# A change to a kernel

A Trainium2 kernel in raw Bass. Each change is traced through the code before it is run; then its result is given, and at the end why.

## The inputs

From the reference program:

~~~python
kernel_name = 'mk_macaron_d2_jaxref_r4_5e682b'
~~~

The reference program's inputs, by name, type and shape:

~~~text
L0_attn_x: float32 [2, 1024, 512]
L0_attn_Wq: float32 [512, 512]
L0_attn_bq: float32 [512]
L0_attn_Wk: float32 [128, 512]
L0_attn_bk: float32 [128]
L0_attn_Wv: float32 [128, 512]
L0_attn_bv: float32 [128]
L0_attn_Wo: float32 [512, 512]
L0_attn_bo: float32 [512]
L0_ffn_gate_w: float32 [512, 1536]
L0_ffn_up_w: float32 [512, 1536]
L0_ffn_down_w: float32 [1536, 512]
L0_ffn_gate_scale: float32 [1536]
L0_ffn_up_scale: float32 [1536]
L0_ffn_down_scale: float32 [512]
L1_attn_w_attn: float32 [512, 1536]
L1_attn_w_proj: float32 [512, 512]
L1_ffn_w_gate: float32 [2048, 512]
L1_ffn_w_up: float32 [2048, 512]
L1_ffn_w_down: float32 [512, 2048]
~~~

## The kernel

This version passes the check below. Parts that the changes do not touch are left out, as marked.

~~~python
from collections import defaultdict
from contextlib import ExitStack
import numpy as np
import concourse.bass as bass
from concourse import mybir
F32 = mybir.dt.float32
F32R = mybir.dt.float32r
F16 = mybir.dt.float16
BF16 = mybir.dt.bfloat16
FP8 = mybir.dt.float8e4
ALU = mybir.AluOpType
ACT = mybir.ActivationFunctionType
AX = mybir.AxisListType
P = 128
# ... lines 15 to 19 left out
CH = 512
NC = TOK // CH
CT = CH // P
HEADS, HD = 16, 32
HPG = P // HD
KV0 = 4
VW = HD + 1
HALF = P // 2
EPS = 1e-5
MASKED = -1e30
FP8_TRN_MAX = 240.0
NAN_SCALE = 3.4e38 / 232.0
P_SCALE_LN = float(np.log(1024.0))
HI, LO = 0, 1
THREE = ((HI, HI), (HI, LO), (LO, HI))
STAGES = ("f0", "a0", "f0", "f1", "a1", "f1")
HIDDEN = {"f0": 1536, "f1": 2048}
WIDE = {"f0": 384, "f1": 256}
GROUPS = {n: HIDDEN[n] // WIDE[n] for n in HIDDEN}
MTS = {n: WIDE[n] // P for n in WIDE}
PARTS = {"f0": 1, "f1": 2}
# ... lines 41 to 47 stand in the diff
    return STAGES[s][0] == "f"
def names_of_group(s, g):
    return "qk" if g == 0 or STAGES[s] == "a1" else "q"
class Beside:
    def __init__(self, plan):
        self.plan, self.waiting, self.running, self.every, self.ticks = plan, [], [], 1, 0
    def tick(self, start=True):
        for job in list(self.running):
            self.advance(job)
        self.ticks += 1
        if start and self.waiting and self.ticks % self.every == 0:
            self.start(self.waiting.pop(0))
    def start(self, job):
        self.running.append(job)
        self.advance(job)
    def advance(self, job):
        self.plan += job.pop(0)
        if not job:
            self.running = [j for j in self.running if j is not job]
    def busy(self, job):
        return any(j is job for j in self.waiting + self.running)
    def finish(self, job):
        while self.busy(job):
            self.tick()
    def flush(self):
        while self.waiting or self.running:
            self.tick()
def make_plan():
    plan = []
    norms, weights = Beside(plan), Beside(plan)
    last_norm = {}
    def tick():
        norms.tick()
        weights.tick()
    def norm(s, c):
# ... lines 83 to 85 left out
        norms.waiting += jobs
# ... lines 87 to 103 left out
    def ffn(s):
        kind = STAGES[s]
        groups, mts = GROUPS[kind], MTS[kind]
        plan.append(("begin", s))
        weights.waiting += ffn_weights(s, 0, ("down",))
        pending = None
        def down(g, c):
            for i in range(CT):
                plan.append(("down", s, g, c, i))
                tick()
        for g in range(groups):
            for c in range(NC):
# ... lines 116 to 119 left out
                if c == 1 or c == 0 and g > 0:
                    weights.flush()
                weights.every = 2 if c > 0 else 1
                if c == 1 and g + 1 < groups:
                    weights.waiting += ffn_weights(s, g + 1, ("gate", "up", "down"))
                if g == groups - 1 and s + 1 < len(STAGES):
                    if c == 1:
                        weights.waiting += first_weights(s + 1)
                    if c > 1:
                        norm(s + 1, c - 2)
                for m in range(mts):
                    plan.append(("gu", s, g, c, m))
                    if m > 0:
                        plan.append(("a_lo", s, g, c, m - 1))
                        tick()
                plan.append(("a_lo", s, g, c, mts - 1))
                tick()
                if pending:
                    down(*pending)
                pending = (g, c)
        down(*pending)
        weights.every = 1
        weights.flush()
        norms.flush()
    def attention(s):
        grouped = STAGES[s] == "a0"
# ... lines 146 to 158 stand in the diff
            first.waiting += group_jobs(0)
# ... lines 160 to 168 stand in the diff
            def row_unit(u):
                n, i = divmod(u, ST)
                if n < HEADS:
                    plan.append(("row", s, b, n, (u - AHEAD) % ST))
                    if i == ST - 1:
                        side.start([[], [("m_tp", s, b, n)], [("m_lo", s, b, n)]])
            if grouped:
                for t in range(ST):
                    plan.append(("bias_x", s, b, t))
            side = Beside(plan)
            if grouped:
                side.waiting += [[[("v_chunk", s, b, c)], [("v_turn", s, b, c)],
                                  [("v_out", s, b, c)]] for c in range(2)]
            else:
                side.waiting += [[[("v_tile", s, b, t)], [("v_out", s, b, t)]]
                                 for t in range(ST)]
            tiles, wait = len(side.waiting), 2
            for u in range(-wait, AHEAD):
                side.tick(start=(u + wait) * tiles // (AHEAD + wait)
                          != (u + wait - 1) * tiles // (AHEAD + wait))
                if u >= 0:
                    row_unit(u)
            side.flush()
            units = HPG * ST
            beside = {}
            last = (HPG - 1) * units
            behind = []
            def times_v(n, jt):
                plan.append(("pv", s, b, n, jt))
                if jt == ST - 1:
                    side.start([[], [("take", s, b, n)], [], [], [("y_turn", s, b, n)],
                                [("y_fin", s, b, n)]])
            for u in range(HEADS * ST):
                n, i = divmod(u, ST)
                g, at = divmod(u, units)
                if at == 0 and g + 1 < HPG:
                    beside.update({u + 2 * k: job for k, job in enumerate(group_jobs(g + 1))})
                if at == 20 and g + 2 < HPG:
                    beside.update({u + 2 * k: job for k, job in
                                   enumerate(group_weights(s, b, g + 2))})
                if u == last + 2:
                    jobs = [split(s, "o", b, k) for k in range(KT)]
                    if b + 1 < BATCH:
                        jobs += group_weights(s, b + 1, 0) + group_weights(s, b + 1, 1)
                    else:
                        jobs += first_weights(s + 1)
                    step = (units - 4) // len(jobs)
                    beside.update({u + step * k: job for k, job in enumerate(jobs)})
                side.tick(start=False)
                row_unit(u + AHEAD)
                for z in range(1 if SEQ - i * P <= CH else 2):
# ... lines 220 to 228 stand in the diff
                    for j, when in enumerate((17, 18, 24, 31)):
                        if at == when:
                            for m in ("q" if grouped else "qk"):
                                plan.append(("stack", s, b, m, g + 1, j))
            for unit in behind:
                times_v(*unit)
            side.flush()
            if b + 1 < BATCH:
                beside_o.waiting += [split(s, "v", b + 1, k) for k in range(v_pieces)]
            for half in range(2):
                if b + 1 < BATCH:
                    norm(s, half + 2)
                else:
                    norm(s + 1, half)
            plan.extend([("y_tp", s, b, 0), ("y_tp", s, b, 1)])
            for t in range(ST):
                if t % 2 == 0 and t + 2 < ST:
                    plan.extend([("y_tp", s, b, t + 2), ("y_tp", s, b, t + 3)])
                norms.tick()
                beside_o.tick()
                plan.append(("oproj", s, b, t))
            norms.flush()
    plan += [("x_in", t) for t in range(CT)]
    norm(0, 0)
    weights.waiting += first_weights(0)
    tick()
    plan += [("x_in", t) for t in range(CT, 2 * CT)]
    tick()
    plan += [("x_in", t) for t in range(2 * CT, NT)]
    while weights.waiting or weights.running or norms.waiting or norms.running:
        tick()
    norm(0, 1)
    for s in range(len(STAGES)):
        (ffn if is_ffn(s) else attention)(s)
    return plan
RAISED = {
    "ln_stats": ("ln_bn", "ln_mv", "ln_ve", "ln_rs", "ln_sh"), "ln_norm": ("ln_nm",),
    "ln_tp": ("ln_tp", "ln_hi"), "ln_lo": ("ln_lo",),
# ... lines 267 to 273 stand in the diff
    "key": ("s_k", "exp"), "e_mask": ("e_mask",), "pv": ("pv",), "take": ("y_take",), "y_turn": ("y_turn",),
    "y_fin": ("y_rec", "y_fin"),
    "y_tp": ("y_tp", "y_hi", "y_lo"), "oproj": ("o_proj", "x_add"),
}
def raised(step):
    kind = step[0]
    if kind == "down":
        return ("down", "dso", "x_pool") if STAGES[step[1]] == "f0" else ("down", "x_add")
    if kind == "piece_out":
        return ("rope", "qk_hi", "qk_lo") if STAGES[step[1]] == "a0" else ("qk_hi", "qk_lo")
    return RAISED.get(kind, ())
class Order:
    def __init__(self, plan):
        counts, kinds = defaultdict(int), defaultdict(int)
        self.value, self.place, self.names = {}, {}, set()
        for step in plan:
            for name in raised(step):
                counts[name] += 1
                self.value[name, step] = counts[name]
                self.names.add(name)
            self.place[step] = kinds[step[0]]
            kinds[step[0]] += 1
    def at(self, name, *step):
        return self.value[name, step]
    def nth(self, *step):
        return self.place[step]
def bank_turns(plan):
    banks, earlier, used = {}, {}, {}
    slots, accs, acc_at = list(range(6)), [6, 7], 0
    for step in plan:
        kind = step[0]
        width = 0
        if kind in ("gu",) or kind == "row" and (step[4] + 1) * P > CH:
            width = 2
        elif kind in ("ln_tp", "piece", "v_tile", "v_chunk", "v_turn", "row", "m_tp", "key",
                      "y_turn", "y_tp") or kind == "down" and step[4] >= 2:
            width = 1
        if width:
            age = {bank: n for n, bank in enumerate(slots)}
            first = min(range(6 - width + 1),
                        key=lambda i: max(age[j] for j in range(i, i + width)))
            mine = list(range(first, first + width))
            for bank in mine:
                slots.remove(bank)
                slots.append(bank)
# ... lines 319 to 324 left out
        earlier[step] = [(used[bank], k) for bank, k in
                         ((b, used.get(b) and banks[used[b]].index(b)) for b in mine)
                         if bank in used]
# ... lines 328 to 330 left out
def strip_turns(plan, size):
    place, before, at = {}, {}, defaultdict(int)
    held = defaultdict(list)
    for step in plan:
# ... lines 335 to 340 left out
        at[key] = end = begin + width
        place[unit] = (begin, end)
        over = [u for u, lo, hi in held[key] if lo < end and hi > begin]
        before[unit] = over[-1] if over else None
        held[key] = [(u, lo, hi) for u, lo, hi in held[key] if not (lo < end and hi > begin)]
        held[key].append((unit, begin, end))
# ... lines 347 to 349 left out
        self.engine, self.met = engine, {}
    def wait_ge(self, sem, value):
        if self.met.get(sem.name, 0) < value:
            self.met[sem.name] = value
            self.engine.wait_ge(sem, value)
def build(nc, a, out):
    plan = make_plan()
    order = Order(plan)
    at, nth = order.at, order.nth
    banks, bank_earlier = bank_turns(plan)
    e32_place, e32_before = strip_turns(plan, E32)
    with ExitStack() as ctx:
        def sbuf(scope, name, shape, dt=F32):
            return scope.enter_context(nc.sbuf_tensor(name, shape, dt))
        sem = {n: ctx.enter_context(nc.semaphore(n)) for n in sorted(order.names)}
# ... lines 365 to 367 left out
        stacked = {n: [ctx.enter_context(nc.semaphore(f"{n}_st{j}")) for j in range(HPG)]
# ... lines 369 to 396 left out
        psum = ctx.enter_context(nc.psum_tensor("psum", [P, 8, 512], F32))
        wflat = wmem[:].rearrange("p a b d -> p (a b d)")
        T = {}
        for s, kind in enumerate(STAGES):
            t = T[s] = {}
            with ExitStack() as sc:
# ... lines 403 to 421 left out
                else:
# ... lines 423 to 425 left out
                    t["kst"] = sbuf(sc, f"{tag}kst", [P, HPG, SEQ], F32R)
                    t["qst"] = sbuf(sc, f"{tag}qst", [P, HPG, SEQ], F32R)
# ... lines 428 to 442 left out
                    with ExitStack() as part:
                        t["vw"].append([sbuf(part, f"{tag}vw0{p}", [P, vp, D], F32R)
                                        for p in range(2)])
                    for b in range(BATCH):
                        with ExitStack() as part:
                            t["e32"].append(sbuf(part, f"{tag}e32{b}", [P, E32]))
                            t["masked"].append([sbuf(part, f"{tag}masked{b}{i}", [P, SEQ], BF16)
                                                for i in range(2)])
                            t["ysb"].append([sbuf(part, f"{tag}ysb{b}{i}", [HALF + VW, CH])
                                             for i in range(2)])
                        with ExitStack() as part:
                            if b + 1 < BATCH:
                                t["vw"].append([sbuf(part, f"{tag}vw{b + 1}{p}", [P, vp, D], F32R)
                                                for p in range(2)])
                            t["yT"].append([[sbuf(part, f"{tag}yT{b}{i}{p}", [P, KT, 2, P], F32R)
# ... lines 458 to 464 left out
        def h_read(s, c):
            if not is_ffn(s) and c >= 2:
                return sem["proj"], at("proj", *last_piece(s, 0, HPG - 1, 2 * (c % 2) + 1))
# ... lines 468 to 474 left out
            return sem["proj"], at("proj", *last_piece(s - 1, 1, HPG - 1, 2 * c + 1))
# ... lines 476 to 489 left out
            return sem[name], at(name, "down", s, g - 1, t // CT, t % CT)
        def w_source(s, name, g, i):
            if is_ffn(s):
                return a[name + STAGES[s][1]][g][:, i * D:(i + 1) * D]
            row = {"q": g[1], "k": g[1], "v": i, "o": i}[name] if name in "qk" else i
            return a[name + STAGES[s][1]][row]
# ... lines 496 to 504 left out
        def w_read(s, name, g, i):
            p = s - 1
            if is_ffn(s):
                if g >= 2:
                    read = [(sem["down"], at("down", "down", s, g - 2, NC - 1, CT - 1))]
# ... lines 510 to 515 left out
                    return [(sem["down"], at("down", "down", p, GROUPS[STAGES[p]] - 2, NC - 1,
                                             CT - 1))]
                return [(sem["proj"], at("proj", *last_piece(p, 1, HPG - 1, 3)))]
# ... lines 519 to 524 left out
                read = [(sem["down"], at("down", "down", p, GROUPS[STAGES[p]] - 2, NC - 1,
                                         CT - 1))]
                return read + [(kept[GROUPS["f0"] - 2], 3 * PIECES * 16)] if p == 0 else read
            if name == "v":
                return [(sem["pv"], at("pv", "pv", s, 0, HEADS - 1, ST - 1))] if g else \
                    [x_done(p, NT - 1)]
            last = [("stack", s, g, n, HPG - 1 if n == "q" or STAGES[s] == "a1" else 0, j)
                    for n in "qk" for j in range(HPG)]
            return [stack_in(*step) for step in last]
        def w_ready(s, name, g):
            if is_ffn(s):
                i = KT * WIDE[STAGES[s]] // D - 1
                if s and STAGES[s] == "f0":
                    return back[name][g % 2], PIECES * 16 * (g // 2 + 1)
                if s == 0:
                    return sem["q_out"], at("q_out", "q_b", s, name, g, i)
                return sem["w_lo"], at("w_lo", "w_split", s, name, g, i)
            i = KT - 1 if name == "o" or name == "v" and STAGES[s] == "a1" else 0
            return sem["w_lo"], at("w_lo", "w_split", s, name, g, i)
        stack_count = defaultdict(int)
        stack_value = {}
# ... lines 546 to 552 stand in the diff
        def k_stack(s, b, n):
            g, j = divmod(n, HPG)
            return ("stack", s, b, "k", g if STAGES[s] == "a1" else 0, j)
        raw_steps = [step for step in plan if step[0] == "w_in"]
        q_steps = [step[1:] for step in plan if step[0] == "q8"]
        def q_set_of(piece):
            return T[0]["q_sets"][nth("q8", *piece) % 3]
        def q_before(piece):
            k = nth("q8", *piece)
            return q_steps[k - 3] if k >= 3 else None
        def kept_of(name, g, i):
            return rounded[("gate", "up", "down").index(name), g, i]
        def all_kept(on):
            for g in range(GROUPS["f0"]):
                on.wait_ge(kept[g], 3 * PIECES * 16)
        def raw_read(k):
            piece = raw_steps[k][1:]
            if STAGES[piece[0]] == "f0":
                return [(sem["q_half"], at("q_half", "q8", *piece)),
                        (sem["q_low"], at("q_low", "q8", *piece))]
# ... lines 573 to 576 left out
        def read_by(step, k):
# ... lines 578 to 580 left out
            if kind == "piece":
                name = "rope" if STAGES[step[1]] == "a0" else "qk_lo"
                return sem[name], at(name, "piece_out", *step[1:])
# ... lines 584 to 589 left out
            if kind == "m_tp":
                return sem["m_lo"], at("m_lo", "m_lo", *step[1:])
            name = {"gu": "prod", "row": "row_max", "key": "exp", "v_chunk": "v_bias",
# ... lines 593 to 596 left out
        tmp_steps = [step for step in plan if step[0] in ("ln_norm", "v_chunk") or
                     step[0] == "piece_out" and STAGES[step[1]] == "a0"]
        tmp_place = {step: k for k, step in enumerate(tmp_steps)}
        def tmp_read(k):
            step = tmp_steps[k]
            name, *reader = {"ln_norm": ("ln_tp", "ln_tp"), "v_chunk": ("v_tp", "v_turn"),
                             "piece_out": ("qk_lo", "piece_out")}[step[0]]
# ... lines 604 to 606 left out
        def head_of(s, n):
            g, j = divmod(n, HPG)
            return (HPG * j + g, j, j) if STAGES[s] == "a0" else (n, j, n)
        def last_v(s):
            return (2 if STAGES[s] == "a0" else ST) - 1
        def halves(ps, width):
            return ps[:, 0:1, 0:width] if width <= CH else ps[:, :, 0:width // 2]
        def key_cols(jt):
            width = SEQ - jt * P
# ... lines 616 to 618 left out
        scale = float(1.0 / np.sqrt(np.float32(HD)))
# ... lines 620 to 622 left out
        def tensor_program(pe):
            on = Waits(pe)
            def bank_of(step):
                for before, k in bank_earlier[step]:
                    on.wait_ge(*read_by(before, k))
                first, n = banks[step][0], len(banks[step])
                return psum[:, first:first + n, :]
            def products(out_, terms, done):
                for n, (w, m) in enumerate(terms):
                    ins = pe.matmul(out_, w, m, start=n == 0, stop=n == len(terms) - 1)
                ins.then_inc(done, 1)
            def ln_tp(s, t):
                on.wait_ge(const, CONSTS)
                on.wait_ge(sem["ln_nm"], at("ln_nm", "ln_norm", s, t))
                ps = bank_of(("ln_tp", s, t))
                buf = tmp_of(("ln_norm", s, t))
                for k in range(KT):
                    ins = pe.transpose(ps[:, 0, k * P:(k + 1) * P], buf[:, k * P:(k + 1) * P],
                                       ident[:])
                ins.then_inc(sem["ln_tp"], 1)
            def gu(s, g, c, m):
# ... lines 644 to 646 left out
                ps = bank_of(("gu", s, g, c, m))
                on.wait_ge(sem["ln_lo"], at("ln_lo", "ln_lo", s, c * CT + CT - 1))
                for i, name in enumerate(("gate", "up")):
                    on.wait_ge(*w_ready(s, name, g))
                    views = [q.rearrange("p (k m) -> p k m", k=KT) for q in T[s]["w"][g % 2][i]]
                    products(ps[:, i, :], [(views[wp][:, k, m * P:(m + 1) * P], h[hp][:, k, :])
                                           for k in range(KT) for wp, hp in pairs], sem[name])
            def down(s, g, c, i):
# ... lines 655 to 657 left out
                ps = bank_of(("down", s, g, c, i))
# ... lines 659 to 662 left out
                products(ps[:, 0, :], [(act_[ap][:, m, i * P:(i + 1) * P], wd[wp][:, m, :])
                                       for m in range(mts) for ap, wp in pairs], sem["down"])
            def piece(s, b, n, g, i):
                first = 0 if n == "q" else 2
                cols = slice(i * CH // 2, (i + 1) * CH // 2)
                ps = bank_of(("piece", s, b, n, g, i))
                on.wait_ge(*w_ready(s, n, (b, g)))
                on.wait_ge(sem["ln_lo"], at("ln_lo", "ln_lo", s, (2 * b + i // 2) * CT + CT - 1))
                wv = [wmem[:, g % 2, first + p, :].rearrange("p (k m) -> p k m", k=KT)
                      for p in range(2)]
                products(ps[:, 0, 0:CH // 2], [(wv[wp][:, k, :], hA[hp][:, k, cols])
                                               for k in range(KT) for wp, hp in THREE],
                         sem["proj"])
            def v_tile(s, b, t):
                ps = bank_of(("v_tile", s, b, t))
# ... lines 678 to 680 left out
                products(ps[:, 0, :], [(hA[hp][:, k, t * P:(t + 1) * P], vw[wp][:, k, :])
                                       for k in range(KT) for wp, hp in THREE], sem["v_mm"])
            def v_chunk(s, b, c):
                ps = bank_of(("v_chunk", s, b, c))
                on.wait_ge(*w_ready(s, "v", b))
                on.wait_ge(sem["ln_lo"], at("ln_lo", "ln_lo", s, (2 * b + c) * CT + CT - 1))
                wv = [q[:, 0, :].rearrange("p (k m) -> p k m", k=KT) for q in T[s]["vw"][b]]
                products(ps[:, 0, :], [(wv[wp][:, k, :], hA[hp][:, k, c * CH:(c + 1) * CH])
                                       for k in range(KT) for wp, hp in THREE], sem["v_mm"])
            def v_turn(s, b, c):
                ps = bank_of(("v_turn", s, b, c))
                buf = tmp_of(("v_chunk", s, b, c))
                on.wait_ge(sem["v_bias"], at("v_bias", "v_chunk", s, b, c))
                for i in range(CT):
                    ins = pe.transpose(ps[:, 0, i * P:(i + 1) * P], buf[:, i * P:(i + 1) * P],
                                       ident[:])
                ins.then_inc(sem["v_tp"], 1)
            def row(s, b, n, i):
                q_st, k_st = T[s]["qst"], T[s]["kst"]
                g, j = divmod(n, HPG)
                width = (i + 1) * P
                cols = max(width, 2 * P)
                pieces = 1 if cols <= CH else 2
                ps = bank_of(("row", s, b, n, i))
                on.wait_ge(*stack_in("stack", s, b, "q", g, j))
# ... lines 706 to 713 stand in the diff
                on.wait_ge(sem["row_max"], at("row_max", "row", s, b, n, LAST_ROW))
                pe.transpose(ps[0:ST, 0, 0:P], T[s]["negmax"][n % 2][:],
                             ident[:]).then_inc(sem["m_tp"], 1)
            def key(s, b, n, jt, z):
                q_st, k_st = T[s]["qst"], T[s]["kst"]
                j = n % HPG
                width, cols, pieces, pw = key_cols(jt)
# ... lines 721 to 728 stand in the diff
                v = T[s]["v"]
                begin, end = e32_place[s, b, n, jt]
                e = T[s]["e32"][b][:, begin:end].rearrange("p (t c q) -> p t c q", c=2, q=HALF)
                _, _, pieces, _ = key_cols(jt)
                if jt == 0:
                    bank_of(("pv", s, b, n, jt))
                bank = banks["pv", s, b, n, 0][0]
                on.wait_ge(sem["v_ones"], at("v_ones", "v_ones", s))
                on.wait_ge(sem["v_out"], at("v_out", "v_out", s, b, last_v(s)))
                on.wait_ge(sem["exp"], at("exp", "key", s, b, n, jt, pieces - 1))
                on.wait_ge(sem["e_mask"], at("e_mask", "e_mask", s, b, n, jt))
                for c in range(2):
                    ins = pe.matmul(psum[c * HALF:c * HALF + VW, bank, jt * HALF:CH],
                                    v[:, jt, kv, :], e[:, :, c, :], start=jt == 0,
                                    stop=jt == ST - 1, skip_group_check=True)
                ins.then_inc(sem["pv"], 1)
            def y_turn(s, b, n):
                ysb = T[s]["ysb"][b][n % 2]
                ps = bank_of(("y_turn", s, b, n))
                on.wait_ge(sem["y_take"], at("y_take", "take", s, b, n))
                for i in range(CT):
                    ins = pe.transpose(ps[:, 0, i * P:i * P + HALF + VW],
                                       ysb[:, i * P:(i + 1) * P],
                                       ident[0:HALF + VW, 0:HALF + VW])
                ins.then_inc(sem["y_turn"], 1)
            def y_tp(s, b, t):
                y = T[s]["y"]
                ps = bank_of(("y_tp", s, b, t))
                on.wait_ge(sem["y_fin"], at("y_fin", "y_fin", s, b, HEADS - 1))
                for k in range(KT):
                    ins = pe.transpose(ps[:, 0, k * P:(k + 1) * P], y[:, t, k * P:(k + 1) * P],
                                       ident[:])
                ins.then_inc(sem["y_tp"], 1)
            def oproj(s, b, t):
                yt, o_w = T[s]["yT"][b][t // 2 % 2], T[s]["o_w"]
                ps = bank_of(("oproj", s, b, t))
                on.wait_ge(sem["y_lo"], at("y_lo", "y_tp", s, b, t // 2 * 2 + 1))
                on.wait_ge(*w_ready(s, "o", b))
                products(ps[:, 0, :], [(yt[yp][:, k, t % 2, :], o_w[wp][k]) for k in range(KT)
                                       for wp, yp in THREE], sem["o_proj"])
            steps = {"ln_tp": ln_tp, "gu": gu, "down": down, "piece": piece, "v_tile": v_tile,
                     "v_chunk": v_chunk, "v_turn": v_turn, "row": row, "m_tp": m_tp, "key": key,
# ... lines 771 to 774 left out
        def scalar_program(act):
# ... lines 776 to 788 left out
            def ln_tp(s, t):
                c = t // CT
                first, _ = banks["ln_tp", s, t][0], 0
                src = psum[:, first, :].rearrange("p (k q) -> p k q", k=KT)
# ... lines 793 to 841 left out
                    on.wait_ge(sem["down"], at("down", "down", s, g2, c2, CT - 1))
# ... lines 843 to 845 left out
            def stage_read(s, b, n, g):
                if g > 0:
                    for j in range(HPG):
# ... lines 849 to 851 left out
            def piece_out(s, b, n, g, i):
                cols = slice(i * CH // 2, (i + 1) * CH // 2)
                dst = T[s]["stage"][n][HI][:, cols]
                stage_read(s, b, n, g)
                if STAGES[s] == "a0":
                    buf = tmp_of(("piece_out", s, b, n, g, i))
                    on.wait_ge(sem["rope"], at("rope", "piece_out", s, b, n, g, i))
                    act.activation(dst, buf[:, 0:CH // 2], ACT.Copy).then_inc(sem["qk_hi"], 1)
                else:
                    src = psum[:, banks["piece", s, b, n, g, i][0], 0:CH // 2]
                    on.wait_ge(sem["proj"], at("proj", "piece", s, b, n, g, i))
                    act.activation(dst, src, ACT.Copy,
# ... lines 864 to 872 left out
            def v_out(s, b, t):
# ... lines 874 to 877 left out
                src = psum[:, banks[fill][0], :].rearrange("p (t h d) -> p t h d", h=kv, d=HD)
# ... lines 879 to 881 left out
                act.activation(T[s]["v"][:, tiles, :, 0:HD], src,
                               ACT.Copy).then_inc(sem["v_out"], 1)
            def m_tp(s, b, n):
                src = psum[0:ST, banks["m_tp", s, b, n][0], 0:P]
                k = nth("m_tp", s, b, n)
                if k >= 2 and n >= 2:
                    on.wait_ge(m_in[n % 2], 32 * (nth("m_lo", s, b, n) // 2))
                on.wait_ge(sem["m_tp"], at("m_tp", "m_tp", s, b, n))
                act.activation(T[s]["mrow"][n % 2][HI][:], src, ACT.Copy).then_inc(sem["m_hi"], 1)
            def key(s, b, n, jt, z):
                width, cols, pieces, pw = key_cols(jt)
                skip = cols - width
                begin_, _ = e32_place[s, b, n, jt]
                src = psum[:, banks["key", s, b, n, jt, z][0], skip:pw]
                before = e32_before[s, b, n, jt]
# ... lines 897 to 900 left out
                on.wait_ge(sem["s_k"], at("s_k", "key", s, b, n, jt, z))
                act.activation(T[s]["e32"][b][:, begin_ + z * pw:begin_ + (z + 1) * pw - skip],
# ... lines 903 to 921 left out
            steps = {"begin": begin, "ln_tp": ln_tp, "w_split": w_split, "q8": q8_, "q_a": q_a,
                     "gu": gu, "ln_norm": ln_norm, "piece_out": piece_out, "v_chunk": v_chunk, "v_out": v_out, "m_tp": m_tp,
# ... lines 924 to 927 left out
        def vector_program(dve):
# ... lines 929 to 995 left out
                    on.wait_ge(sem["down"], at("down", "down", s, g2, c2, CT - 1))
                hi, lo = [q[:, m, :] for q in t["a"][n % 2]]
                on.wait_ge(sem["a_hi"], at("a_hi", "gu", s, g, c, m))
                dve.tensor_tensor(lo, t["prod"][k % 2][:], hi.bitcast(F32),
                                  ALU.subtract).then_inc(sem["a_lo"], 1)
            def down(s, g, c, i):
                step = ("down", s, g, c, i)
                t, tile = T[s], c * CT + i
                src = psum[:, banks[step][0], :]
                if STAGES[s] == "f0":
                    k = nth(*step)
                    before = [b for b in plan_downs[s] if nth(*b) == k - 2]
                    for b in before:
                        on.wait_ge(sem["x_pool"], at("x_pool", *b))
                    on.wait_ge(scales_in, 48 * (1 + (s > 0)))
                    on.wait_ge(sem["down"], at("down", *step))
                    dve.scalar_tensor_tensor(t["dso"][k % 2][:], src, 0.5, t["ds"][:], ALU.mult,
                                             ALU.mult).then_inc(sem["dso"], 1)
                else:
                    on.wait_ge(*x_before(s, g, tile))
                    on.wait_ge(sem["down"], at("down", *step))
# ... lines 1017 to 1029 stand in the diff
                        on.wait_ge(*stack_in("stack", s, b, n, g - 1, j))
                elif b > 0:
                    on.wait_ge(sem["o_proj"], at("o_proj", "oproj", s, b - 1, ST - 1))
            def piece_out(s, b, n, g, i):
                t = T[s]
                step = ("piece_out", s, b, n, g, i)
                cols = slice(i * CH // 2, (i + 1) * CH // 2)
                src = psum[:, banks["piece", s, b, n, g, i][0], 0:CH // 2]
                hi, lo = [q[:, cols] for q in t["stage"][n]]
                if STAGES[s] == "a0":
                    k = tmp_place[step]
                    buf = tmp[k % 2]
                    col = t["bcol"][:, g:g + 1] if n == "q" else t["bcol"][:, 4:5]
                    on.wait_ge(*tmp_read(k - 2))
                    on.wait_ge(bias_in, 6 * 16)
                    on.wait_ge(sem["proj"], at("proj", "piece", s, b, n, g, i))
                    dve.scalar_tensor_tensor(buf[:, 0:CH // 2], src, col, t["rope"][n][:, cols],
                                             ALU.add, ALU.mult).then_inc(sem["rope"], 1)
                    stage_read(s, b, n, g)
                    on.wait_ge(sem["qk_hi"], at("qk_hi", *step))
                    dve.tensor_tensor(lo, buf[:, 0:CH // 2], hi.bitcast(F32),
# ... lines 1051 to 1060 left out
            def row(s, b, n, i):
                step = ("row", s, b, n, i)
                first, k = banks[step][0], len(banks[step])
# ... lines 1064 to 1067 left out
                scores = halves(psum[:, first:first + k, :], width)
# ... lines 1069 to 1077 left out
            def m_lo(s, b, n):
                hi, lo = T[s]["mrow"][n % 2]
                on.wait_ge(sem["m_hi"], at("m_hi", "m_tp", s, b, n))
                if n >= 2:
                    on.wait_ge(m_in[n % 2], 32 * (nth("m_lo", s, b, n) // 2))
                dve.tensor_tensor(lo[:], psum[0:ST, banks["m_tp", s, b, n][0], 0:P],
                                  hi[:].bitcast(F32), ALU.subtract).then_inc(sem["m_lo"], 1)
            def y_fin(s, b, n):
                head, _, _ = head_of(s, n)
# ... lines 1087 to 1091 left out
                dve.reciprocal(rden[:].unsqueeze(3),
                               src[:, :, :, HD:VW]).then_inc(sem["y_rec"], 1)
# ... lines 1094 to 1096 left out
                dve.tensor_tensor(y[:, :, :, head * HD:(head + 1) * HD], src[:, :, :, 0:HD],
                                  rden[:].unsqueeze(3).to_broadcast([P, CT, 2, HD]),
                                  ALU.mult).then_inc(sem["y_fin"], 1)
            def y_tp(s, b, t):
                src = psum[:, banks["y_tp", s, b, t][0], :].rearrange(
                    "p (k t q) -> p k t q", k=KT, t=2)
                half = slice(t % 2 * HALF, (t % 2 + 1) * HALF)
                hi, lo = [q[:, :, :, half] for q in T[s]["yT"][b][t // 2 % 2]]
                if t >= 4:
                    on.wait_ge(sem["o_proj"], at("o_proj", "oproj", s, b, t // 2 * 2 - 3))
                on.wait_ge(sem["y_hi"], at("y_hi", "y_tp", s, b, t))
                dve.tensor_tensor(lo, src, hi.bitcast(F32),
                                  ALU.subtract).then_inc(sem["y_lo"], 1)
            def oproj(s, b, t):
                tile = b * ST + t
                src = psum[:, banks["oproj", s, b, t][0], :]
                if STAGES[s] == "a0":
                    on.wait_ge(sem["x_pool"], at("x_pool", "bias_x", s, b, t))
                else:
                    on.wait_ge(*x_done(s - 1, tile))
                on.wait_ge(sem["o_proj"], at("o_proj", "oproj", s, b, t))
                dve.tensor_tensor(x[:, tile, :], src, x[:, tile, :],
# ... lines 1119 to 1125 stand in the diff
                    steps[kind](*where)
        def gpsimd_program(pool):
            on = Waits(pool)
            pool.memset(ident[:], 0.0).then_inc(const, 1)
            pool.memset(mask_q[:], 0.0).then_inc(const, 1)
            pool.memset(minus_half[:], -0.5).then_inc(const, 1)
            pool.memset(p_scale[:], P_SCALE_LN).then_inc(const, 1)
            pool.memset(minus_max[:], -FP8_TRN_MAX).then_inc(const, 1)
            pool.wait_ge(const, 5)
            pool.affine_select(out=ident[:], in_=ident[:], compare_op=ALU.not_equal, fill=1.0,
                               base=0, pattern=[[-1, P]],
                               channel_multiplier=1).then_inc(const, 1)
            pool.affine_select(out=mask_q[:, SEQ - P:SEQ], in_=mask_q[:, SEQ - P:SEQ],
                               compare_op=ALU.is_ge, fill=MASKED, base=0, pattern=[[-1, P]],
                               channel_multiplier=1).then_inc(const, 1)
            def begin(s):
                if s:
                    on.wait_ge(*x_done(s - 1, NT - 1))
                    all_kept(on)
            def ln_stats(s, t):
# ... lines 1146 to 1151 left out
                                   ALU.pow).then_inc(sem["ln_rs"], 1)
                on.wait_ge(sem["ln_rs"], at("ln_rs", "ln_stats", s, t))
                pool.tensor_scalar(shift[:, t:t + 1], meanvar[:, t, 0:1], rstd[:, t:t + 1], -1.0,
                                   ALU.mult, ALU.mult).then_inc(sem["ln_sh"], 1)
            def w_split(*piece):
                buf, _, _ = raw_of(piece)
                hi, lo = w_place(*piece)
                for free in w_read(*piece):
                    on.wait_ge(*free)
                on.wait_ge(sem["w_hi"], at("w_hi", "w_split", *piece))
                pool.tensor_tensor(lo, buf[:], hi.bitcast(F32),
                                   ALU.subtract).then_inc(sem["w_lo"], 1)
            def down(s, g, c, i):
                if STAGES[s] != "f0":
                    return
                step, tile = ("down", s, g, c, i), c * CT + i
                on.wait_ge(*x_before(s, g, tile))
                on.wait_ge(sem["ln_nm"], at("ln_nm", "ln_norm", s, tile))
                on.wait_ge(sem["dso"], at("dso", *step))
                pool.tensor_tensor(x[:, tile, :], x[:, tile, :], T[s]["dso"][nth(*step) % 2][:],
# ... lines 1172 to 1177 stand in the diff
                on.wait_ge(sem["exp"], at("exp", "key", s, b, n, jt, 0))
                pool.affine_select(out=block, in_=block, compare_op=ALU.is_ge, fill=0.0, base=0,
                                   pattern=[[1, P]],
                                   channel_multiplier=-1).then_inc(sem["e_mask"], 1)
            def bias_x(s, b, t):
                tile = b * ST + t
                on.wait_ge(*x_done(s - 1, tile))
                on.wait_ge(sem["ln_nm"], at("ln_nm", "ln_norm", s, tile))
                on.wait_ge(bias_in, 6 * 16)
# ... lines 1187 to 1193 stand in the diff
                    steps[kind](*where)
        def sync_program(sp):
            on = Waits(sp)
            def begin(s):
                if s:
                    on.wait_ge(*x_done(s - 1, NT - 1))
                    all_kept(on)
                t = T[s]
                if STAGES[s] == "f0":
                    sp.dma_start(t["gs"][:], a["gscale"]).then_inc(scales_in, 16)
                    sp.dma_start(t["us"][:], a["uscale"]).then_inc(scales_in, 16)
                    sp.dma_start(t["ds"][:],
                                 a["dscale"].partition_broadcast(P)).then_inc(scales_in, 16)
                if STAGES[s] == "a0":
                    sp.dma_start(t["rope"]["q"][:], a["rope"][0]).then_inc(bias_in, 16)
                    sp.dma_start(t["rope"]["k"][:], a["rope"][1]).then_inc(bias_in, 16)
                    sp.dma_start(t["bcol"][:, 0:4], a["bq"]).then_inc(bias_in, 16)
                    sp.dma_start(t["bcol"][:, 4:5], a["bk"]).then_inc(bias_in, 16)
                    sp.dma_start(t["bcol"][:, 5:6], a["bv"]).then_inc(bias_in, 16)
                    sp.dma_start(t["bo"][:], a["bo"].partition_broadcast(P)).then_inc(bias_in, 16)
            def x_in_(t):
                sp.dma_start(x[:, t, :], x_rows[t]).then_inc(x_in[t], 16)
            def w_in(*piece):
                buf, landed, _ = raw_of(piece)
                k = nth("w_in", *piece)
                if k >= 2:
                    for free in raw_read(k - 2):
                        on.wait_ge(*free)
                sp.dma_start(buf[:], w_source(*piece)).then_inc(landed, 16)
            def w_keep(s, name, g, i):
                on.wait_ge(sem["q_out"], at("q_out", "q_b", s, name, g, i))
                sp.dma_start(kept_of(name, g, i),
                             w_place(s, name, g, i)[0].bitcast(F32)).then_inc(kept[g], 16)
            def w_back(s, name, g, i):
                for free in w_read(s, name, g, i):
                    on.wait_ge(*free)
                all_kept(on)
                sp.dma_start(w_place(s, name, g, i)[0].bitcast(F32),
                             kept_of(name, g, i)).then_inc(back[name][g % 2], 16)
            def stack(s, b, n, g, j):
                t = T[s]
# ... lines 1235 to 1242 stand in the diff
                    on.wait_ge(sem["s_k"],
                               at("s_k", "key", s, b - 1, (HPG - 1) * HPG + j, ST - 1, 0))
                for r, part in enumerate(order_):
# ... lines 1246 to 1260 stand in the diff
            steps = {"begin": begin, "x_in": x_in_, "w_in": w_in, "w_keep": w_keep,
                     "w_back": w_back, "stack": stack, "m_lo": m_lo}
            for kind, *where in plan:
                if kind in steps:
                    steps[kind](*where)
            for t in range(NT):
                on.wait_ge(*x_done(len(STAGES) - 1, t))
                sp.dma_start(out_rows[t], x[:, t, :]).then_inc(stored, 16)
            sp.wait_ge(stored, 16 * NT)
        with nc.Block() as block:
            block.sync(sync_program)
            block.tensor(tensor_program)
            block.scalar(scalar_program)
            block.vector(vector_program)
            block.gpsimd(gpsimd_program)
def rope_table():
    inv = np.float32(10000.0) ** (np.float32(-2.0) * np.arange(HD // 2, dtype=np.float32)
                                  / np.float32(HD))
    theta = np.arange(SEQ, dtype=np.float32)[:, None] * inv[None, :]
    table = np.tile((np.cos(theta) + np.sin(theta)).T, (2 * HPG, 1)).astype(np.float32)
    return np.stack([table / np.sqrt(np.float32(HD)), table]).astype(np.float32)
def layouts(i):
# ... lines 1283 to 1293 left out
    def regroup(w):
        return w.reshape(*w.shape[:-1], HPG, HPG, HD).swapaxes(-3, -2).reshape(w.shape)
    wa = i["L1_attn_w_attn"]
    return {
# ... lines 1298 to 1305 left out
        "q0": cols(regroup(i["L0_attn_Wq"].T)), "k0": cols(i["L0_attn_Wk"].T),
        "v0": cols(i["L0_attn_Wv"].T), "o0": rows(i["L0_attn_Wo"].T),
        "bq": regroup(i["L0_attn_bq"]).reshape(HPG, P).T, "bk": i["L0_attn_bk"].reshape(P, 1),
# ... lines 1309 to 1324 left out
~~~

## The check

Each version is built for the chip and then run in the instruction-level simulator with its race detector on. The run must end, and the outputs must be finite and agree with the reference within bounds. A version can fail by a data race, a semaphore race, a deadlock, NaN or inf, wrong values, a read of memory that it has not written, or a refusal by the build. The simulator fills memory that was never written with NaN and refuses most reads of bytes that still belong to an earlier tile.

## Change 1, to the kernel above

~~~diff
--- before.py
+++ after.py
@@ -41,7 +41,8 @@
 PIECES = KT * WIDE["f0"] // D
 AHEAD = 12
 FIRST_ROW, LAST_ROW = -AHEAD % ST, (ST - 1 - AHEAD) % ST
-PV_LAG = 3
+PV_BLOCKS, PV_LAG = 4, 2
+STACK = 3 * HD
 E32 = 5632
 CLEAR_UNITS = HPG * ST
 def is_ffn(s):
@@ -146,13 +147,12 @@
         norms.flush()
         plan.append(("begin", s))
         plan.append(("v_ones", s))
+        plan.append(("k_ones", s))
         beside_o = Beside(plan)
         v_pieces = 1 if grouped else KT
         beside_o.waiting += [split(s, "v", 0, k) for k in range(v_pieces)]
         for b in range(BATCH):
-            first, clears = Beside(plan), Beside(plan)
-            if b == 0:
-                clears.waiting += [[[("clear", s, j)]] for j in range(HPG)]
+            first = Beside(plan)
             def group_jobs(g):
                 return [[[("piece", s, b, n, g, i)], [("piece_out", s, b, n, g, i)]]
                         for n in names_of_group(s, g) for i in range(4)]
@@ -160,9 +160,7 @@
             while first.waiting or first.running:
                 first.tick()
                 beside_o.tick()
-                clears.tick()
             beside_o.flush()
-            clears.flush()
             for j in range(HPG):
                 for n in "qk":
                     plan.append(("stack", s, b, n, 0, j))
@@ -220,9 +218,9 @@
                     plan.append(("key", s, b, n, i, z))
                 plan.append(("e_mask", s, b, n, i))
                 behind.append((n, i))
-                if len(behind) > PV_LAG and i % 2 == 1:
-                    times_v(*behind.pop(0))
-                    times_v(*behind.pop(0))
+                if len(behind) == PV_BLOCKS + PV_LAG:
+                    for _ in range(PV_BLOCKS):
+                        times_v(*behind.pop(0))
                 if u in beside:
                     side.start(beside.pop(u))
                 if g + 1 < HPG:
@@ -267,7 +265,7 @@
     "w_split": ("w_hi", "w_lo"), "q8": ("q_half", "q_low"),
     "q_a": ("q_up", "q_down", "q_big"), "q_b": ("q_nan", "q_over", "q_out"),
     "gu": ("gate", "up", "silu", "prod", "a_hi"), "a_lo": ("a_lo",),
-    "clear": ("q_clear", "k_clear", "k_put"), "v_ones": ("v_ones",),
+    "k_ones": ("k_ones",), "v_ones": ("v_ones",),
     "piece": ("proj",), "v_tile": ("v_mm",), "v_chunk": ("v_mm", "v_bias"), "v_turn": ("v_tp",),
     "v_out": ("v_out",), "bias_x": ("x_pool",),
     "row": ("s_q", "row_max"), "m_tp": ("m_tp", "m_hi"), "m_lo": ("m_lo",),
@@ -546,7 +544,7 @@
         for step in plan:
             if step[0] == "stack":
                 n, j = step[3], step[5]
-                stack_count[n, j] += 64 if n == "q" else 48
+                stack_count[n, j] += 48
                 stack_value[step] = stack_count[n, j]
         def stack_in(*step):
             return stacked[step[3]][step[5]], stack_value[step]
@@ -706,8 +704,8 @@
                 on.wait_ge(*stack_in(*k_stack(s, b, n)))
                 pw = cols // pieces
                 for z in range(pieces):
-                    ins = pe.matmul(ps[:, z, 0:pw], q_st[:, j, i * P:(i + 1) * P],
-                                    k_st[:, j, z * pw:(z + 1) * pw], start=True, stop=True)
+                    ins = pe.matmul(ps[:, z, 0:pw], q_st[0:STACK, j, i * P:(i + 1) * P],
+                                    k_st[0:STACK, j, z * pw:(z + 1) * pw], start=True, stop=True)
                 ins.then_inc(sem["s_q"], 1)
             def m_tp(s, b, n):
                 ps = bank_of(("m_tp", s, b, n))
@@ -721,8 +719,9 @@
                 q0 = SEQ - cols
                 ps = bank_of(("key", s, b, n, jt, z))
                 on.wait_ge(m_in[n % 2], 32 * (nth("m_lo", s, b, n) // 2 + 1))
-                pe.matmul(ps[:, 0, 0:pw], k_st[:, j, jt * P:(jt + 1) * P],
-                          q_st[:, j, q0 + z * pw:q0 + (z + 1) * pw], start=True,
+                on.wait_ge(sem["k_ones"], at("k_ones", "k_ones", s))
+                pe.matmul(ps[:, 0, 0:pw], k_st[0:STACK + 2, j, jt * P:(jt + 1) * P],
+                          q_st[0:STACK + 2, j, q0 + z * pw:q0 + (z + 1) * pw], start=True,
                           stop=True).then_inc(sem["s_k"], 1)
             def pv(s, b, n, jt):
                 _, _, kv = head_of(s, n)
@@ -1017,13 +1016,6 @@
                     dve.scalar_tensor_tensor(x[:, tile, :], src, 0.5, x[:, tile, :], ALU.mult,
                                              ALU.add).then_inc(sem["x_add"], 1)
             plan_downs = {s: [p for p in plan if p[:2] == ("down", s)] for s in range(len(STAGES))}
-            def clear(s, j):
-                q_st, k_st = T[s]["qst"], T[s]["kst"]
-                dve.memset(q_st[3 * HD:P, j, :].bitcast(F32), 0.0).then_inc(sem["q_clear"], 1)
-                dve.memset(k_st[3 * HD:P, j, :].bitcast(F32), 0.0).then_inc(sem["k_clear"], 1)
-                on.wait_ge(sem["k_clear"], at("k_clear", "clear", s, j))
-                dve.memset(k_st[3 * HD:3 * HD + 2, j, :].bitcast(F32),
-                           1.0).then_inc(sem["k_put"], 1)
             def stage_read(s, b, n, g):
                 if g > 0:
                     for j in range(HPG):
@@ -1119,7 +1111,7 @@
                                   ALU.add).then_inc(sem["x_add"], 1)
             steps = {"begin": begin, "ln_stats": ln_stats, "ln_lo": ln_lo,
                      "q8": q8_, "q_b": q_b, "gu": gu, "a_lo": a_lo, "down": down,
-                     "clear": clear, "piece_out": piece_out, "row": row, "m_lo": m_lo,
+                     "piece_out": piece_out, "row": row, "m_lo": m_lo,
                      "y_fin": y_fin, "y_tp": y_tp, "oproj": oproj}
             for kind, *where in plan:
                 if kind in steps:
@@ -1172,6 +1164,11 @@
                                    ALU.add).then_inc(sem["x_pool"], 1)
             def v_ones(s):
                 pool.memset(T[s]["v"][:, :, :, HD:VW], 1.0).then_inc(sem["v_ones"], 1)
+            def k_ones(s):
+                on.wait_ge(sem["v_ones"], at("v_ones", "v_ones", s))
+                pool.memset(T[s]["kst"][STACK:STACK + 2, :, :].bitcast(F32),
+                            1.0).then_inc(sem["k_ones"], 1)
+                on.wait_ge(sem["k_ones"], at("k_ones", "k_ones", s))
             def e_mask(s, b, n, jt):
                 begin, _ = e32_place[s, b, n, jt]
                 block = T[s]["e32"][b][:, begin:begin + P]
@@ -1187,7 +1184,7 @@
                 pool.tensor_tensor(x[:, tile, :], x[:, tile, :], T[s]["bo"][:],
                                    ALU.add).then_inc(sem["x_pool"], 1)
             steps = {"begin": begin, "ln_stats": ln_stats, "w_split": w_split,
-                     "down": down, "v_ones": v_ones, "bias_x": bias_x,
+                     "down": down, "v_ones": v_ones, "k_ones": k_ones, "bias_x": bias_x,
                      "e_mask": e_mask}
             for kind, *where in plan:
                 if kind in steps:
@@ -1235,8 +1232,6 @@
                 st = t["qst"] if n == "q" else t["kst"]
                 order_ = (HI, LO, HI) if n == "q" else (HI, HI, LO)
                 on.wait_ge(sem["qk_lo"], at("qk_lo", "piece_out", s, b, n, g, 3))
-                on.wait_ge(sem["q_clear"], at("q_clear", "clear", s, j))
-                on.wait_ge(sem["k_put"], at("k_put", "clear", s, j))
                 if g > 0:
                     on.wait_ge(sem["s_k"], at("s_k", "key", s, b, (g - 1) * HPG + j, ST - 1, 0))
                 elif b > 0:
@@ -1246,15 +1241,11 @@
                     sp.dma_start(st[r * HD:(r + 1) * HD, j, :].bitcast(F32),
                                  t["stage"][n][part][j * HD:(j + 1) * HD, :].bitcast(F32)
                                  ).then_inc(stacked[n][j], 16)
-                if n == "q":
-                    sp.dma_start(st[3 * HD:3 * HD + 2, j, :].bitcast(F32),
-                                 t["kst"][P - 2:P, j, :].bitcast(F32)
-                                 ).then_inc(stacked[n][j], 16)
             def m_lo(s, b, n):
                 t, j = T[s], n % HPG
                 ready = (("m_hi", "m_tp"), ("m_lo", "m_lo"))
                 for p, (name, kind) in enumerate(ready):
-                    dst = t["qst"][3 * HD + p:3 * HD + p + 1, j, :].bitcast(F32)
+                    dst = t["qst"][STACK + p:STACK + p + 1, j, :].bitcast(F32)
                     on.wait_ge(sem[name], at(name, kind, s, b, n))
                     sp.dma_start(dst.rearrange("o (i q) -> o i q", q=P),
                                  t["mrow"][n % 2][p][:].bitcast(F32)).then_inc(m_in[n % 2], 16)
~~~

### Trace

1. Hunks in order.
- `PV_BLOCKS, PV_LAG = 4, 2`, new `STACK = 96`.
- Plan: `("k_ones", s)` follows `("v_ones", s)`; the `clear` jobs, their tick and their flush go.
- `behind` is drained four at a time when it holds six: order of `pv`, and through it `take`, `y_turn`, `y_fin`, `e32` strips, banks.
- `RAISED`: `q_clear`, `k_clear`, `k_put` go, `k_ones` comes.
- `stack_count` is 48 for both names.
- `row` contracts over partitions 0:96; `key` over 0:98, after a wait on `k_ones`.
- VectorE `clear` is removed; GpSimd `k_ones` writes `kst[96:98]`.
- SP `stack` loses two waits and the fourth DMA into `qst[96:98]`; `m_lo` renames `3 * HD` to `STACK`.

2. Sizes. `HPG = 128 // 32 = 4`. The lines for SEQ and ST are left out. The pv output `jt * HALF:CH` holds 64 columns per tile up to 512, and `units = HPG * ST` is tested against `at == 31`, so ST = 8, SEQ = 1024, units = 32. `FIRST_ROW = -12 % 8 = 4`, `LAST_ROW = -5 % 8 = 3`.

3. Stack counts. `stack` now issues three DMAs with `then_inc(stacked[n][j], 16)`: 48 per step for q and for k. `stack_value` for q, j gives 48, 96, 144, 192 in batch 0 of a0, and the count matches the increments at every step.

4. Who writes what `row` reads? Partitions 0:96 of `qst[:, j]` and `kst[:, j]` are the three stack DMAs `st[r * HD:(r + 1) * HD, j, :]`, all SEQ columns. `row` waits on `stack_in("stack", s, b, "q", g, j)` and `stack_in(*k_stack(s, b, n))`. The rows 96:128 that contributed zero before are out of the contraction, so the scores are the same sum.

5. Who writes what `key` reads? `qst[96:98, j]` is written by the two `m_lo` DMAs of head n, each over the whole row `(i q)`, 16 each on `m_in[n % 2]`; `key` waits `32 * (nth // 2 + 1)`: 32 for n = 0 and 1, 64 for n = 2, 256 for n = 15 of the first batch. `kst[96:98]` for all j is written by the `k_ones` memset, and `key` waits `sem["k_ones"]` at 1 for a0 and 2 for a1. Partitions 98:128 are no longer read. Rows 0:96 were waited on by `row` earlier in TensorE's program.

6. The removed fourth DMA also ordered something: is `m_lo` of head n now free to overwrite `qst[96:98, j]` while `key` of head n−4 reads it? SP `stack` for group g waits `s_k` at `("key", s, b, (g - 1) * HPG + j, ST - 1, 0)`. `row` of head n waits on that stack, `m_tp` waits `row_max` of `LAST_ROW`, and SP `m_lo` waits `m_hi` and `m_lo`. For b = 1, g = 0 the wait is on the last key of head 12 + j of batch 0. The chain holds the write behind the old reads.

7. Waits lost with `clear`. SP `stack` waited on `q_clear` and `k_put`. The first stack DMA of a stage writes SBUF that an earlier stage's scope used. SP `begin(s)` waits `x_done(s - 1, NT - 1)` and `all_kept`, and `begin` precedes every `stack` in the plan. The stack rows 0:96 are disjoint from the memset's rows 96:98, so those two need no order.

8. The `k_ones` memset and its neighbours. GpSimd `begin(s)` makes the same two waits, covering the reuse of the `kst` bytes. Before it stands `v_ones`, and `k_ones` waits on `sem["v_ones"]`; after it the engine waits on its own `k_ones` increment. The Trainium skill's GPSIMD Engine Reference warns that consecutive Pool instructions are not a barrier between cores; both sides here carry a wait. The operand is SBUF, fp32 by bitcast, starts at partition 96, two partitions, 4096 elements, dim 0 stepping one row: an ordinary memory operation for that engine.

9. Matmul operands. Both start at partition 0 with 96 or 98 rows, the outputs are unchanged, each within a bank. The Trainium skill's page "TensorE: Matmul & The Clock Gate" ties the tile's row position to the operands' start partition, which is 0 for both, so no two row tiles arise. A contraction below 128 rows is also what `ident[0:HALF + VW, ...]` gives `y_turn`, 97 rows. Whether float32r restricts the row count, the Trainium skill does not say; this stays open.

10. The pv schedule. `behind` grows by one per u. At u = 5 it holds 6 and units 0–3 go; it holds 2, reaches 6 at u = 9 and units 4–7 go. So pops occur at u = 4k + 1, units u−5..u−2. Head n: jt 0–3 at u = 8n + 5, jt 4–7 at u = 8n + 9. Last pop u = 125, units 120–123; units 124–127 remain and `for unit in behind` emits them. Order within a head is kept, so `start=jt == 0` still comes first. Each pv follows its `key` and `e_mask` in the plan.

11. Old schedule for comparison: pops at odd u of units u−3, u−2, so jt = 7 of head n went at u = 8n + 9 as well. The job `take, y_turn, y_fin` therefore starts at the same u: `take` at 8n + 10, `y_turn` at 8n + 13, `y_fin` at 8n + 14. Accumulator banks 6 and 7: the assignment lines are left out. With alternation head n + 2 reuses the bank at u = 8n + 21 (formerly 8n + 19), after `take`. Both the dependency and plan order hold.

12. Does the `e32` strip ring overrun? Widths are `SEQ - jt * P`: 1024, 896, 768, 640, 512, 384, 256, 128. When key u is issued, the unread units are at most u−5..u, at u = 4k + 1. At u = 8n + 5: jt 0–5, 1024 + 896 + 768 + 640 + 512 + 384 = 4224. At u = 8n + 9: jt 4–7 and the next head's 0, 1: 1280 + 1920 = 3200. The wrap lines are left out. With a wrap to 0 when a strip does not fit, the waste is under the width of the wrapped strip, at most 1023: 4224 + 1023 = 5247 < 5632. So the strip `e32_before` names always has its pv earlier in the plan, and ScalarE's wait on it (lines left out) cannot close a cycle with TensorE.

13. Slot banks 0–5. `bank_turns` is computed from the plan, and pv does not use those slots; positions of `y_turn`, `m_tp`, `row`, `key` are unchanged by step 11, so their rotation is the same. `y_turn` at 8n + 13 enters by `side.tick` before that trip's pvs, in both versions.

14. First pv at u = 5 waits `v_ones` and `v_out`, both emitted before the loop. `CLEAR_UNITS` remains defined and names no semaphore in the printed lines.

15. Weighing. No step found an unordered pair, a miscounted semaphore or an unwritten read. The riskiest new access is `key` reading `kst[96:98]` and `qst[96:98]` without the clears; it is closed by `on.wait_ge(sem["k_ones"], ...)` and the `m_in` wait. What remains is a possible build refusal of the 96- or 98-row float32r matmul or the two-partition GpSimd memset, and an unseen wait that depended on the pv lag. The forecast is a pass.

Verdict before the run: it passes the check (chance of passing: 80 in 100).

### Result

The version passed the check. It also gave the right result on a Trainium2 chip.

## Why change 1 passed

A near version failed with a data race:

~~~text
RaceCondition: Serialization hazard (Pool instruction with Q7 core 6 writing SBUF partitions 96-111 then Pool instruction with Q7 core 0 writing SBUF partitions 96-111): the earlier instruction is Pool instruction #152 and engine Pool is only synchronized with Pool instructions through #151 when the current instruction issues; two Q7 cores both reading, or both writing, the same 16 SBUF partitions at the same time can corrupt data and hang the Pool engine (seen on trn2 hardware). Make the Pool engine wait for the earlier instruction's completion before it issues the current one.
Earlier instruction:
[cut]
~~~

From that version to this one:

~~~diff
--- before.py
+++ after.py
@@ -1166,6 +1166,8 @@
                 pool.memset(T[s]["v"][:, :, :, HD:VW], 1.0).then_inc(sem["v_ones"], 1)
             def k_ones(s):
+                on.wait_ge(sem["v_ones"], at("v_ones", "v_ones", s))
                 pool.memset(T[s]["kst"][STACK:STACK + 2, :, :].bitcast(F32),
                             1.0).then_inc(sem["k_ones"], 1)
+                on.wait_ge(sem["k_ones"], at("k_ones", "k_ones", s))
             def e_mask(s, b, n, jt):
                 begin, _ = e32_place[s, b, n, jt]
~~~

The most fragile spot was the new GpSimd memset in `k_ones`, which writes `kst[STACK:STACK + 2]`, partitions 96 and 97, directly after the `v_ones` memset, which writes all 128 partitions of `v`. The bytes are disjoint, but the rule that decides the case, stated in the message, forbids two Q7 cores both writing the same 16 SBUF partitions at once. The near version lacked both waits, and the message reports core 6 writing partitions 96-111 in Pool instruction #152, then core 0 writing the same partitions. The earlier is likely `v_ones`, the later likely `k_ones`; the pair is not named. On trn2 this has been seen to corrupt data and hang the engine, as the message says; the near version was not run on a chip. `on.wait_ge(sem["v_ones"], at("v_ones", "v_ones", s))` holds the memset until `v_ones` has completed. The trailing `on.wait_ge(sem["k_ones"], ...)` gives the same order to the next Pool instruction; no run of a version lacking only that wait is shown.

The Trainium skill's GPSIMD Engine Reference says consecutive Pool instructions do not order the cores.

The rest holds because `row` contracts over 0:96 and `key` over 0:98, all written under waits: three stack DMAs (48), `m_in`, `k_ones`.

The trace in hindsight. Step 8 decided it: it named both waits around the `k_ones` memset and the cross-core warning, though not the rule on two cores writing the same 16 partitions that the message states. The values 32, 64 and 256 in step 5 hold for a0 (`32 * (15 // 2 + 1)` = 256); for a1 they are larger, since `nth` counts `m_lo` steps over the whole plan. Step 2 inferred SEQ and ST from left-out lines; steps 11 and 12 rested on unseen bank assignment and strip wrap. The build and the chip run settle step 9's doubt on 96- and 98-row float32r matmuls, and step 15's on the two-partition memset and the pv lag.

To carry over. When a GpSimd instruction on a few partitions is added next to Pool instructions that cover the same 16-partition group, check for a wait on the neighbour's completion semaphore before it and on its own after it, even when the tensors differ.
